# A change to a kernel

A Trainium2 kernel in raw Bass for eight cores. Each change is traced through the code before it is run; then its result is given, and at the end why.

## The inputs

From the reference program:

~~~python
kernel_name = 'mk_hybrid_d1_jaxref_r8_ac3e63'
~~~

The reference program's inputs, by name, type and shape, before any split over the cores:

~~~text
L0_attn_a_x: float32 [16, 512, 128]
L0_attn_a_qkv_w: float32 [128, 384]
L0_attn_a_qkv_b: float32 [384]
L0_attn_a_out_w: float32 [128, 128]
L0_attn_a_out_b: float32 [128]
L0_attn_b_qkv_w: float32 [128, 384]
L0_attn_b_qkv_b: float32 [384]
L0_attn_b_out_w: float32 [128, 128]
L0_attn_b_out_b: float32 [128]
L0_ffn_ln_gamma: float32 [128]
L0_ffn_ln_beta: float32 [128]
L0_ffn_fc1_q: int32 [128, 512]
L0_ffn_fc1_scales: float32 [1, 512]
L0_ffn_fc1_bias: float32 [512]
L0_ffn_fc2_q: int32 [512, 128]
L0_ffn_fc2_scales: float32 [4, 128]
L0_ffn_fc2_bias: float32 [128]
~~~

## The kernel

This version passes the check below.

~~~python
from contextlib import ExitStack
import concourse.bass as bass
from concourse import mybir
from concourse.alu_op_type import AluOpType as ALU
F32 = mybir.dt.float32
BF16 = mybir.dt.bfloat16
I32 = mybir.dt.int32
ACT = mybir.ActivationFunctionType
AX_X = mybir.AxisListType.X
P = 128
CORES = 8
BATCH, TOK, D = 16, 512, 128
SEQS = BATCH // CORES
HEADS, HD = 16, 8
ROT = HD // 2
FF = 512
LAYERS = 2
ITEMS = LAYERS * SEQS
HALVES = 2 * ITEMS
R = TOK // P
HR = R // 2
HT = TOK // 2
FC = FF // P
GROUPS = 4 * HALVES
STEPS = 4 * GROUPS
TERMS = 8
MAX_TERM = TERMS - 1
MAX_PARTS = 4
MAX_ROWS = 4 * MAX_PARTS
VCOLS = 32
VROW = HEADS * VCOLS + VCOLS
SCALE = HD ** -0.5
EPS = 1e-5
PAIRS_SWAPPED = [p ^ ROT for p in range(32)]
VEC_RING, ACT_RING, PBUF = 3, 4, 4
ROPE_ON_VECTOR = (0,)
SUM_ON_VECTOR = (0, 1)
SPLIT_ON_VECTOR = (0, 1)
LOADS = ((0, 2), (2, 4), (4, 8))
PICKED = (0, 2)
PICKS = LOADS[0][1]
WARM_UP = (11, 47)
WARM_STEPS = 11
PART_DMAS = 5
LAG, GAP = 8, 8
MAX_T, O_T = 3.6, 2.85
PV_T = 1.75
V_FIRST = 3.2
BEFORE = {"ln_stat": -1, "ln_in": 1, "x_t": 1.5, "qk": 3.5, "swap": 5.5, "rope": 5.5, "rope_sum": 6.55,
          "split_hi": 9.5, "split_rest": 9.6, "first_parts": 7.7, "split_mid": 10.5, "split_lo": 12.1,
          "other_parts": 12, "stack": 13, "v": 4.5}
BY_ITEM = ("first_parts", "other_parts", "stack")
SECOND_SEQUENCE = (4, 14)
BEHIND = {"x_biased": -6, "attn_t": 2.5, "out": 4, "ln_post": 5.5, "h_t": 8.5, "fc1": 10.5, "fc1_b": 11.5,
          "silu": 11.5, "silu_b": 12.6, "x2_base": 13.5, "fc2": 13.5, "next": 17.5}
SOON = (1, 3)
BEHIND_SOON = {"x_biased": -6, "attn_t": 2, "out": 3, "ln_post": 4, "h_t": 6.5, "fc1": 7.5, "fc1_b": 8.7, "silu": 9.5,
               "silu_b": 10.5, "x2_base": 7, "fc2": 11.5, "next": 12.5}
BEFORE_SOON = {"ln_stat": -0.9, "ln_in": 0.9, "x_t": 3, "qk": 4.2, "swap": 5, "rope": 6.2, "rope_sum": 6.25,
               "split_hi": 9, "split_rest": 9.6, "first_parts": 7.5, "split_mid": 10.6, "split_lo": 11.1,
               "other_parts": 11.5, "stack": 12.5, "v": 10}
def max_step(m):
    return m + (GAP if m >= STEPS // 2 else 0)
def exp_step(e):
    return max_step(e) + LAG
def schedule():
    jobs = []
    def at(time, kind, *index):
        jobs.append((time, len(jobs), (kind,) + index))
    def before(time, kind, u):
        if kind not in BY_ITEM:
            at(time, kind, u)
        elif u % 2:
            at(time, kind, u // 2)
    def gather(time, item):
        for pair in range(PICKS if item in PICKED else 0):
            for side in (1, 0):
                at(time + pair, "pick", item, pair, side)
    at(-50, "warm_up", 0)
    for n, kind in enumerate(BEFORE):
        for u in range(2):
            before(n - 40 if kind != "v" else V_FIRST + u, kind, u)
        if kind == "x_t":
            at(n - 40, "pick_tables")
        if kind == "qk":
            at(n - 40, "warm_up", 1)
    at(-2, "prepare")
    for m in range(WARM_STEPS):
        at(max_step(m) + 0.32, "spin", "before", 2)
    at(max_step(STEPS // 2) + 0.25, "spin", "beside", 10)
    for m in range(STEPS // 2 + 2, STEPS // 2 + GAP):
        at(max_step(m) + 0.32, "spin", "between", 2)
    last = exp_step(STEPS - 1)
    for dt in (0, 1):
        at(last + dt, "spin", "beside", 4)
    for dt, n in ((0.05, 4), (BEHIND_SOON["attn_t"] + 0.15, 3), (BEHIND_SOON["ln_post"] + 2.45, 6),
                  (BEHIND_SOON["h_t"] + 0.15, 2), (BEHIND_SOON["silu"] + 0.05, 2), (BEHIND_SOON["silu_b"] + 0.05, 6)):
        at(last + O_T + dt, "spin", "after", n)
    gather(-0.1, 0)
    for m in range(STEPS):
        at(max_step(m) + 0.3, "max", m)
        at(exp_step(m), "exp", m)
        at(exp_step(m | 1) + PV_T, "pv", m)
    for n in range(GROUPS):
        last = 4 * n + 3
        at(max_step(last) + 0.35, "split_max", n)
        at(max_step(last) + MAX_T, "max_t", n)
        if n % 2:
            at(exp_step(last) + PV_T + 0.05, "o_copy", n // 2)
            at(exp_step(last) + O_T, "o_t", n // 2)
    starts = {2 + n: SECOND_SEQUENCE[n] for n in range(2)}
    for u in range(HALVES):
        t = exp_step(16 * u + 15) + O_T
        behind = BEHIND_SOON if u in SOON else BEHIND
        for kind, dt in behind.items():
            if kind in ("fc1", "silu"):
                at(t + dt + 0.1, kind, u, 0)
            elif kind in ("fc1_b", "silu_b"):
                at(t + dt + 0.1, kind[:-2], u, 1)
            elif kind == "fc2" and u == HALVES - 2:
                at(exp_step(STEPS - 1) + O_T + BEHIND["out"] + 0.2, kind, u)
            elif kind != "next":
                at(t + dt + 0.1, kind, u)
        if u + 4 < HALVES:
            starts[u + 4] = t + behind["next"]
        else:
            at(t + BEHIND["next"] + 10, "store", u)
    for u, t in starts.items():
        for kind, dt in (BEFORE_SOON if u - 4 in SOON else BEFORE).items():
            before(t + dt + 0.1, kind, u)
            if kind == "other_parts" and u % 2:
                gather(t + dt + 0.2, u // 2)
    return [job for _, _, job in sorted(jobs)]
JOBS = schedule()
def places(uses):
    return {use: n for n, use in enumerate(use for job in JOBS for use in uses(job))}
VEC = places(lambda job: [job + (0,), job + (1,)] if job[0] == "max" else
             [job] if job[0] in ("v", "o_t", "out", "fc2") or job[0] == "pick" and job[3] == 0 else [])
ACTQ = places(lambda job: [job + (0,), job + (1,)] if job[0] == "exp" else
              [job] if job[0] in ("x_t", "qk", "max_t", "attn_t", "h_t", "fc1") or job[0] == "pick" and job[3] == 1 else [])
def term_slots(side, n):
    return slice(n, MAX_TERM, 3) if side else slice(3 * n, min(3 * n + 3, MAX_TERM))
def half_of(u):
    item, h = divmod(u, 2)
    return item, item % SEQS, item // SEQS, h
def spread(ap, n):
    return ap.unsqueeze(1).broadcast_to([ap.shape[0], n, ap.shape[1]])
def hybrid_layers(nc, x, w_attn, b_qk, b_v, b_out, gamma, beta, fc1_q, fc1_s, fc1_b, fc2_q, fc2_s, fc2_b,
                  cos_t, sin_t, ident_t, max_row_t, out):
    with ExitStack() as ctx:
        def sb(name, shape, dt=F32):
            return ctx.enter_context(nc.sbuf_tensor(name, shape, dt))
        def ps(name, shape, dt=F32):
            return ctx.enter_context(nc.psum_tensor(name, shape, dt))
        def sem(name):
            return ctx.enter_context(nc.semaphore(name))
        qk_dram = nc.dram_tensor("qk_dram", (2, P, TERMS, TOK), BF16, kind="Internal").ap()
        ident = sb("ident", [P, P])
        ident_bf = sb("ident_bf", [P, P], BF16)
        picker = sb("picker", [P, 2, 3, PICKS, P // TERMS, TERMS], BF16)
        max_row = sb("max_row", [P, 1])
        cos_sb = sb("cos_sb", [P, TOK])
        sin_sb = sb("sin_sb", [P, TOK])
        w_sb = sb("w_sb", [P, LAYERS, 4, D])
        qk_bias = sb("qk_bias", [P, LAYERS, 2])
        v_bias = sb("v_bias", [P, LAYERS, D])
        out_bias = sb("out_bias", [P, LAYERS, D])
        gamma_sb = sb("gamma_sb", [P, 1])
        beta_sb = sb("beta_sb", [P, 1])
        q1_int = sb("q1_int", [P, FF], I32)
        q2_int = sb("q2_int", [P, FC, D], I32)
        s1 = sb("s1", [P, FF])
        s2 = sb("s2", [P, FC, D])
        w1 = sb("w1", [P, FF])
        w2 = sb("w2", [P, FC, D])
        fc1_bias = sb("fc1_bias", [P, FC])
        fc2_bias = sb("fc2_bias", [P, D])
        fc2_bias_half = sb("fc2_bias_half", [P, D])
        neg_half = sb("neg_half", [P, HR])
        fill = sb("fill", [P, 2, HT], BF16)
        x_all = sb("x_all", [P, SEQS, R, D])
        stats_in = sb("stats_in", [P, 2, HR, 6])
        mv_in = sb("mv_in", [P, 2, HR, 2])
        var_in = sb("var_in", [P, 2, HR])
        rstd_in = sb("rstd_in", [P, 2, HR])
        xn = sb("xn", [P, 2, HR, D])
        xnT = sb("xnT", [P, 2, TOK])
        lin = sb("lin", [P, 2, 2, HT])
        swapped = sb("swapped", [P, 2, 2, HT])
        rope_a = sb("rope_a", [P, 2, 2, HT])
        rope_b = sb("rope_b", [P, 2, 2, HT])
        rotated = sb("rotated", [P, 2, 2, HT])
        rest = sb("rest", [P, 2, 2, HT])
        parts = sb("parts", [P, 2, 3, TOK], BF16)
        qk_stack = [sb(f"qk_stack{i}", [P, 2, HEADS // 2, TOK], BF16) for i in range(2)]
        q_stack, k_stack = [[stack[:, side] for stack in qk_stack] for side in range(2)]
        v_sb = [sb(f"v_sb{i}", [P, R, VROW]) for i in range(2)]
        neg_max = sb("neg_max", [P, 2, HR, 2, 2])
        max_parts = sb("max_parts", [P, 2, HR, 2, MAX_PARTS, 2], BF16)
        max_rest = sb("max_rest", [P, HR, 2, 2])
        max_rows = sb("max_rows", [MAX_ROWS, 2, HT], BF16)
        probs = sb("probs", [P, PBUF, 2, 2, HT])
        o_sb = sb("o_sb", [P, 2, HT])
        l_inv = sb("l_inv", [P, 2, HR, 8])
        attn = sb("attn", [P, 2, HR, D])
        attnT = sb("attnT", [P, 2, HT])
        x_biased = sb("x_biased", [P, 2, HR, D])
        x1 = sb("x1", [P, 2, HR, D])
        stats_post = sb("stats_post", [P, 2, HR, 6])
        mv_post = sb("mv_post", [P, 2, HR, 2])
        var_post = sb("var_post", [P, 2, 2, HR])
        rstd_post = sb("rstd_post", [P, 2, 2, HR])
        hn = sb("hn", [P, 2, HR, D])
        h0 = sb("h0", [P, HR, D])
        x1_h0 = sb("x1_h0", [P, HR, D])
        x2_base = sb("x2_base", [P, 2, HR, D])
        hT = sb("hT", [P, 2, HT])
        fc1_y = sb("fc1_y", [P, FC, HT])
        fc1_t = sb("fc1_t", [P, FC, HT])
        act_sb = sb("act_sb", [P, 2, FC, HT])
        vec_bank = [ps(f"vec_bank{i}", [P, TOK]) for i in range(VEC_RING)]
        act_bank = [ps(f"act_bank{i}", [P, TOK]) for i in range(ACT_RING)]
        o_bank = ps("o_bank", [P, TOK])
        ident_loaded = sem("ident_loaded")
        x_loaded = [sem(f"x_loaded{i}") for i in range(SEQS)]
        w_loaded = sem("w_loaded")
        tables_loaded = sem("tables_loaded")
        const_loaded = sem("const_loaded")
        picker_cleared = sem("picker_cleared")
        picker_ready = sem("picker_ready")
        v_cleared = sem("v_cleared")
        pool_setup = sem("pool_setup")
        fill_ready = sem("fill_ready")
        fill_written = sem("fill_written")
        ident_bf_ready = sem("ident_bf_ready")
        ffn_weights = sem("ffn_weights")
        vec_filled = sem("vec_filled")
        vec_read = sem("vec_read")
        act_filled = sem("act_filled")
        act_read = sem("act_read")
        ln_in_stat = sem("ln_in_stat")
        ln_in_rstd = sem("ln_in_rstd")
        xn_ready = sem("xn_ready")
        rope_products = [sem(f"rope_products{i}") for i in range(2)]
        swapped_ready = sem("swapped_ready")
        rope_sum = [sem(f"rope_sum{i}") for i in range(2)]
        qk_hi = [sem(f"qk_hi{i}") for i in range(2)]
        qk_split = [sem(f"qk_split{i}") for i in range(2)]
        parts_written = sem("parts_written")
        k_loaded = [sem(f"k_loaded{i}") for i in range(len(LOADS))]
        q_loaded = [sem(f"q_loaded{i}") for i in range(len(LOADS) + 1)]
        max_split = sem("max_split")
        rows_loaded = [sem(f"rows_loaded{i}") for i in range(2)]
        pv_done = sem("pv_done")
        o_copied = sem("o_copied")
        l_inverted = sem("l_inverted")
        x_biased_done = sem("x_biased_done")
        ln_post_stat = sem("ln_post_stat")
        ln_post_rstd = sem("ln_post_rstd")
        hn_ready = sem("hn_ready")
        x2_base_done = sem("x2_base_done")
        tanh_done = sem("tanh_done")
        silu_done = sem("silu_done")
        stored = sem("stored")
        block = ctx.enter_context(nc.Block())
        N_CONST, N_TABLES = 10, 3
        def x_half(seq, h):
            return x_all[:, seq, HR * h:HR * h + HR, :]
        def flat(ap):
            return ap.rearrange("p r d -> p (r d)")
        def x_ready(eng, u):
            _, seq, layer, _ = half_of(u)
            if layer == 0:
                eng.wait_ge(x_loaded[seq], 16)
            else:
                eng.wait_ge(vec_read, VEC["fc2", u - 4] + 1)
        def loads(i, item):
            gathered = i < len(LOADS) and LOADS[i][0] < PICKS
            return sum(not (gathered and n in PICKED) for n in range(item + 1))
        def stack_free(eng, item):
            if item >= 2:
                eng.wait_ge(act_filled, ACTQ["exp", 32 * (item - 1) - 1, 1] + 1)
        def v_heads(i):
            halves = v_sb[i][:, :, :].rearrange("p r (o x) -> p r o x", o=2)[:, :, :, 0:HEADS // 2 * VCOLS]
            return halves.rearrange("p r o (m c) -> p r o m c", c=VCOLS)
        def part(u, n):
            return parts[:, :, n, HT * (u % 2):HT * (u % 2) + HT]
        def rope(eng, u):
            h = u % 2
            cols = slice(HT * h, HT * h + HT)
            if u == 0:
                eng.wait_ge(tables_loaded, 16 * N_TABLES)
            eng.wait_ge(act_read, ACTQ["qk", u] + 1)
            if u >= 2:
                eng.wait_ge(rope_sum[h], u // 2)
            eng.tensor_tensor(rope_a[:, h], lin[:, h], spread(cos_sb[:, cols], 2), ALU.mult).then_inc(rope_products[h], 1)
            eng.wait_ge(swapped_ready, u + 1)
            eng.tensor_tensor(rope_b[:, h], swapped[:, h], spread(sin_sb[:, cols], 2), ALU.mult)\
                .then_inc(rope_products[h], 1)
        def rope_add(eng, u):
            h = u % 2
            eng.wait_ge(rope_products[h], 2 * (u // 2) + 2)
            if u >= 2:
                eng.wait_ge(qk_split[h], 3 * (u // 2))
            eng.tensor_tensor(rotated[:, h], rope_a[:, h], rope_b[:, h], ALU.add).then_inc(rope_sum[h], 1)
        def split_rest(eng, u):
            h = u % 2
            eng.wait_ge(qk_hi[h], u // 2 + 1)
            eng.tensor_tensor(rest[:, h], rotated[:, h], part(u, 0), ALU.subtract).then_inc(qk_split[h], 1)
        def split_lo(eng, u):
            h = u % 2
            eng.wait_ge(qk_split[h], 3 * (u // 2) + 2)
            eng.tensor_tensor(part(u, 2), rest[:, h], part(u, 1), ALU.subtract).then_inc(qk_split[h], 1)
        @block.sync
        def _(sp):
            def query_part_out(n, t, m):
                sp.dma_start(qk_dram[0, :, t:t + m, :], parts[:, 0, n:n + 1].to_broadcast([P, m, TOK]))\
                    .then_inc(parts_written, 16)
            def first_parts_out(item):
                if item:
                    for i, loaded in enumerate(k_loaded):
                        sp.wait_ge(loaded, 16 * loads(i, item - 1))
                    for i, loaded in enumerate(q_loaded):
                        sp.wait_ge(loaded, 16 * loads(i, item - 1))
                for hi in qk_hi:
                    sp.wait_ge(hi, item + 1)
                query_part_out(0, 0, 3)
                sp.dma_start(qk_dram[1, :, 6, :], parts[:, 1, 0]).then_inc(parts_written, 16)
            def other_parts_out(item):
                for split in qk_split:
                    sp.wait_ge(split, 3 * item + 2)
                query_part_out(1, 3, 3)
                for split in qk_split:
                    sp.wait_ge(split, 3 * item + 3)
                sp.dma_start(qk_dram[1, :, 0:6, :].rearrange("p (o n) t -> p o (n t)", o=2),
                             parts[:, 1].rearrange("p n t -> p (n t)").unsqueeze(1).broadcast_to([P, 2, 3 * TOK]))\
                    .then_inc(parts_written, 16)
                query_part_out(2, 6, 1)
            def stack_in(item):
                if item == 0:
                    sp.wait_ge(fill_written, 32)
                stack_free(sp, item)
                sp.wait_ge(parts_written, 16 * PART_DMAS * (item + 1))
                src = qk_dram.rearrange("w (p s d) t n -> (s d t) w p n", s=2, d=HD)
                stack = qk_stack[item % 2]
                low, high = slice(0, HT), slice(HT, TOK)
                picked = PICKS if item in PICKED else 0
                for i, (first, end) in enumerate(LOADS):
                    if first < picked:
                        continue
                    sp.dma_start(stack[:, 1, first:end, :], src[:, 1, first:end, :]).then_inc(k_loaded[i], 16)
                    sp.dma_start(stack[:, 0, first:end, low], src[:, 0, first:end, low]).then_inc(q_loaded[i], 16)
                sp.dma_start(stack[:, 0, picked:, high], src[:, 0, picked:, high]).then_inc(q_loaded[len(LOADS)], 16)
            sp.dma_start(x_all[:, 0].rearrange("p r d -> p (r d)"), x[0]).then_inc(x_loaded[0], 16)
            sp.dma_start(ident[:, :], ident_t).then_inc(ident_loaded, 16)
            sp.dma_start(w_sb[:, 0], w_attn[0]).then_inc(w_loaded, 16)
            sp.dma_start(qk_bias[:, :, :], b_qk.rearrange("l k w -> k l w")).then_inc(w_loaded, 16)
            sp.dma_start(cos_sb[:, :], cos_t).then_inc(tables_loaded, 16)
            sp.dma_start(sin_sb[:, :], sin_t).then_inc(tables_loaded, 16)
            sp.dma_start(max_row[:, :], max_row_t).then_inc(tables_loaded, 16)
            sp.dma_start(v_bias[:, :, :].rearrange("p l n -> p (l n)"), b_v.to_broadcast([P, LAYERS * D]))\
                .then_inc(w_loaded, 16)
            sp.wait_ge(fill_ready, 2)
            for s in range(2):
                sp.dma_start(qk_dram[s, :, MAX_TERM, :].rearrange("p (h n) -> p h n", h=2), spread(fill[:, s, :], 2))\
                    .then_inc(fill_written, 16)
            for seq in range(1, SEQS):
                sp.dma_start(x_all[:, seq].rearrange("p r d -> p (r d)"), x[seq]).then_inc(x_loaded[seq], 16)
            for layer in range(1, LAYERS):
                sp.dma_start(w_sb[:, layer], w_attn[layer]).then_inc(const_loaded, 16)
            for dst, src in (
                (out_bias[:, :, :].rearrange("p l n -> p (l n)"), b_out.to_broadcast([P, LAYERS * D])),
                (q1_int[:, :], fc1_q), (s1[:, :], fc1_s.to_broadcast([P, FF])),
                (q2_int[:, :, :], fc2_q.rearrange("(c p) n -> p c n", p=P)),
                (s2[:, :, :].rearrange("p c n -> p (c n)"), fc2_s.to_broadcast([P, FF])),
                (fc1_bias[:, :], fc1_b), (fc2_bias[:, :], fc2_b.to_broadcast([P, D])),
                (gamma_sb[:, :], gamma), (beta_sb[:, :], beta),
            ):
                sp.dma_start(dst, src).then_inc(const_loaded, 16)
            for job in JOBS:
                kind, u = job[0], job[1] if len(job) > 1 else None
                if kind == "first_parts":
                    first_parts_out(u)
                elif kind == "other_parts":
                    other_parts_out(u)
                elif kind == "stack":
                    stack_in(u)
                elif kind == "store":
                    _, seq, _, h = half_of(u)
                    sp.wait_ge(vec_read, VEC["fc2", u] + 1)
                    sp.dma_start(out[seq, :, HT * h:HT * h + HT], flat(x_half(seq, h))).then_inc(stored, 16)
            sp.wait_ge(stored, 16 * HALVES // LAYERS)
        @block.tensor
        def _(pe):
            def vec_slot(job):
                n = VEC[job]
                if n >= VEC_RING:
                    pe.wait_ge(vec_read, n + 1 - VEC_RING)
                return vec_bank[n % VEC_RING]
            def act_slot(use):
                n = ACTQ[use]
                if n >= ACT_RING:
                    pe.wait_ge(act_read, n + 1 - ACT_RING)
                return act_bank[n % ACT_RING]
            def transpose_half(dst, src):
                for r in range(HR):
                    mm = nc.tensor.transpose(dst[:, r * P:(r + 1) * P], src[:, r, :], ident[:, :])
                return mm
            def score_max(m):
                item, qt, a, g = m // 32, 2 * (m // 16 % 2) + m // 2 % 2, m % 2, m // 4 % 4
                for i, (first, _) in enumerate(LOADS):
                    if m % 32 == 2 * first and not (item in PICKED and first < PICKS):
                        pe.wait_ge(k_loaded[i], 16 * loads(i, item))
                        pe.wait_ge(q_loaded[i], 16 * loads(i, item))
                if m % 32 == 16:
                    pe.wait_ge(q_loaded[len(LOADS)], 16 * (item + 1))
                if item in PICKED and m % 32 < PICKS:
                    pe.wait_ge(act_read, ACTQ["pick", item, m % 32, 1] + 1)
                    pe.wait_ge(vec_read, VEC["pick", item, m % 32, 0] + 1)
                for s in range(2):
                    rows = slice(64 * s, 64 * s + 64)
                    nc.tensor.matmul(vec_slot(("max", m, s))[:, :], q_stack[item % 2][rows, 2 * g + a, qt * P:(qt + 1) * P],
                                     k_stack[item % 2][rows, 2 * g + a, :], start=True, stop=True).then_inc(vec_filled, 1)
            def score_exp(e):
                item, h, g, kc, n = e // 32, e // 16 % 2, e // 4 % 4, e % 4, e // 4
                if kc == 0:
                    pe.wait_ge(rows_loaded[n % 2], 16 * (n // 2 + 1))
                banks = [act_slot(("exp", e, s)) for s in range(2)]
                for a in range(2):
                    for s in range(2):
                        rows = slice(64 * s, 64 * s + 64)
                        mm = nc.tensor.matmul(banks[s][:, a * HT:(a + 1) * HT],
                                              k_stack[item % 2][rows, 2 * g + a, kc * P:(kc + 1) * P],
                                              q_stack[item % 2][rows, 2 * g + a, h * HT:(h + 1) * HT],
                                              start=True, stop=True)
                        if a == 1:
                            mm.then_inc(act_filled, 1)
            def weighted_sum(e):
                item, g, kc, n = e // 32, e // 4 % 4, e % 4, e // 4
                if e % 32 == 0:
                    pe.wait_ge(vec_read, VEC["v", 2 * item + 1] + 1)
                odd = n % 2
                if kc == 0 and not odd and n:
                    pe.wait_ge(o_copied, n // 2)
                pe.wait_ge(act_read, ACTQ["exp", e, 1] + 1)
                for a in range(2):
                    for s in range(2):
                        j = 2 * a + s
                        col = HEADS // 2 * VCOLS * odd + VCOLS * (4 * (g // 2) + j)
                        mm = nc.tensor.matmul(o_bank[32 * j:32 * j + 32, 0:HT], v_sb[item % 2][:, kc, col:col + VCOLS],
                                              probs[:, e % PBUF, s, a, :], start=kc == 0 and not odd,
                                              stop=kc == R - 1 and odd == 1)
                mm.then_inc(pv_done, 1)
            for job in JOBS:
                kind, u = job[0], job[1] if len(job) > 1 else None
                if kind == "warm_up":
                    pe.wait_ge(fill_ready, 2)
                    if u:
                        pe.wait_ge(act_read, ACTQ["qk", 1] + 1)
                    for _ in range(WARM_UP[u]):
                        nc.tensor.matmul(o_bank[:, :], fill[:, 0, 0:P], fill[:, :, :].rearrange("p s n -> p (s n)"),
                                         start=True, stop=True)
                elif kind == "spin":
                    _, place, count = job
                    if place == "between":
                        pe.wait_ge(o_copied, GROUPS // 4)
                    elif place == "after":
                        pe.wait_ge(o_copied, GROUPS // 2)
                    for _ in range(count):
                        if place == "beside":
                            nc.tensor.matmul(o_bank[:, HT:TOK], fill[:, 0, 0:P], fill[:, 0, :], start=False, stop=False,
                                             skip_group_check=True)
                        else:
                            nc.tensor.matmul(o_bank[:, :], fill[:, 0, 0:P], fill[:, :, :].rearrange("p s n -> p (s n)"),
                                             start=True, stop=True)
                elif kind == "pick":
                    _, item, pair, side = job
                    if job == ("pick", PICKED[0], 0, 1):
                        pe.wait_ge(picker_ready, 6)
                    for split in qk_split:
                        pe.wait_ge(split, 3 * (item + 1))
                    bank = act_slot(job) if side else vec_slot(job)
                    for n in range(3):
                        mm = nc.tensor.matmul(bank[:, :], picker[:, side, n, pair].rearrange("p a t -> p (a t)"),
                                              parts[:, side, n, :], start=n == 0, stop=n == 2)
                    mm.then_inc(act_filled if side else vec_filled, 1)
                elif kind == "max":
                    score_max(u)
                elif kind == "exp":
                    score_exp(u)
                elif kind == "pv":
                    weighted_sum(u)
                elif kind == "max_t":
                    if u == 0:
                        pe.wait_ge(ident_bf_ready, 1)
                    pe.wait_ge(max_split, 4 * (u + 1))
                    bank = act_slot(job)[:, 0:HT // 2].bitcast(BF16)
                    for r in range(HR):
                        mm = nc.tensor.transpose(bank[0:MAX_ROWS, r * P:(r + 1) * P],
                                                 max_parts[:, u % 2, r].rearrange("p s n a -> p (s n a)"), ident_bf[:, :])
                    mm.then_inc(act_filled, 1)
                elif kind == "o_t":
                    pe.wait_ge(o_copied, u + 1)
                    bank = vec_slot(job)
                    for r in range(HR):
                        mm = nc.tensor.transpose(bank[:, r * P:(r + 1) * P], o_sb[:, u % 2, r * P:(r + 1) * P],
                                                 ident[:, :])
                    mm.then_inc(vec_filled, 1)
                elif kind == "x_t":
                    if u == 0:
                        pe.wait_ge(ident_loaded, 16)
                    pe.wait_ge(xn_ready, u + 1)
                    transpose_half(act_slot(job), xn[:, u % 2]).then_inc(act_filled, 1)
                elif kind == "qk":
                    item, _, layer, h = half_of(u)
                    if item == 0:
                        pe.wait_ge(w_loaded, 48)
                    elif item == SEQS:
                        pe.wait_ge(const_loaded, 16 * N_CONST)
                    pe.wait_ge(act_read, ACTQ["x_t", u] + 1)
                    bank = act_slot(job)
                    for i in range(2):
                        mm = nc.tensor.matmul(bank[:, i * HT:(i + 1) * HT], w_sb[:, layer, i, :],
                                              xnT[:, item % 2, h * HT:(h + 1) * HT], start=True, stop=True)
                    mm.then_inc(act_filled, 1)
                elif kind == "v":
                    item, _, layer, h = half_of(u)
                    bank = vec_slot(job)
                    for r in range(HR):
                        t = (HR * h + r) * P
                        mm = nc.tensor.matmul(bank[:, r * P:(r + 1) * P], xnT[:, item % 2, t:t + P],
                                              w_sb[:, layer, 2, :], start=True, stop=True)
                    mm.then_inc(vec_filled, 1)
                elif kind == "attn_t":
                    pe.wait_ge(vec_read, VEC["o_t", 2 * u + 1] + 1)
                    transpose_half(act_slot(job), attn[:, u % 2]).then_inc(act_filled, 1)
                elif kind == "out":
                    _, _, layer, _ = half_of(u)
                    pe.wait_ge(act_read, ACTQ["attn_t", u] + 1)
                    bank = vec_slot(job)
                    for r in range(HR):
                        mm = nc.tensor.matmul(bank[:, r * P:(r + 1) * P], attnT[:, u % 2, r * P:(r + 1) * P],
                                              w_sb[:, layer, 3, :], start=True, stop=True)
                    mm.then_inc(vec_filled, 1)
                elif kind == "h_t":
                    pe.wait_ge(hn_ready, u + 1)
                    transpose_half(act_slot(job), hn[:, u % 2]).then_inc(act_filled, 1)
                elif kind == "fc1":
                    if u == 0:
                        pe.wait_ge(ffn_weights, 4)
                    pe.wait_ge(act_read, ACTQ["h_t", u] + 1)
                    bank = act_slot(job)
                    for i in range(2):
                        c = 2 * job[2] + i
                        mm = nc.tensor.matmul(bank[:, i * HT:(i + 1) * HT], w1[:, c * P:(c + 1) * P], hT[:, u % 2, :],
                                              start=True, stop=True)
                    mm.then_inc(act_filled, 1)
                elif kind == "fc2":
                    pe.wait_ge(silu_done, 2 * (u + 1))
                    bank = vec_slot(job)
                    for r in range(HR):
                        for c in range(FC):
                            mm = nc.tensor.matmul(bank[:, r * P:(r + 1) * P], act_sb[:, u % 2, c, r * P:(r + 1) * P],
                                                  w2[:, c, :], start=c == 0, stop=c == FC - 1)
                    mm.then_inc(vec_filled, 1)
        @block.scalar
        def _(act):
            for job in JOBS:
                kind, u = job[0], job[1] if len(job) > 1 else None
                if job in ACTQ:
                    act.wait_ge(act_filled, ACTQ[job] + 1)
                if kind == "exp":
                    if u >= PBUF:
                        act.wait_ge(pv_done, u + 1 - PBUF)
                    for s in range(2):
                        n = ACTQ["exp", u, s]
                        act.wait_ge(act_filled, n + 1)
                        nc.scalar.activation(probs[:, u % PBUF, s].rearrange("p a n -> p (a n)"),
                                             act_bank[n % ACT_RING][:, :], ACT.Exp, scale=SCALE).then_inc(act_read, 1)
                elif kind == "max_t":
                    if u >= 2:
                        act.wait_ge(rows_loaded[u % 2], 16 * (u // 2))
                    bank = act_bank[ACTQ[job] % ACT_RING][:, 0:HT // 2].bitcast(BF16)
                    nc.scalar.copy(max_rows[:, u % 2, :], bank[0:MAX_ROWS, :]).then_inc(act_read, 1)
                    half, g = divmod(u, 4)
                    item, _, _, h = half_of(half)
                    act.wait_ge(act_read, ACTQ[job] + 1)
                    act.dma_start(q_stack[item % 2][MAX_TERM::2 * TERMS, 2 * g:2 * g + 2, HT * h:HT * h + HT],
                                  max_rows[:, u % 2, :]).then_inc(rows_loaded[u % 2], 16)
                elif kind == "o_copy":
                    act.wait_ge(pv_done, 8 * (u + 1))
                    if u >= 2:
                        act.wait_ge(vec_filled, VEC["o_t", u - 2] + 1)
                    nc.scalar.copy(o_sb[:, u % 2, :], o_bank[:, 0:HT]).then_inc(o_copied, 1)
                elif kind == "x_t":
                    item, _, _, h = half_of(u)
                    if u >= 4:
                        act.wait_ge(vec_filled, VEC["v", u - 4] + 1)
                    nc.scalar.copy(xnT[:, item % 2, h * HT:(h + 1) * HT], act_bank[ACTQ[job] % ACT_RING][:, 0:HT])\
                        .then_inc(act_read, 1)
                elif kind == "qk":
                    _, _, layer, _ = half_of(u)
                    if u == 0:
                        act.wait_ge(w_loaded, 48)
                    if u >= 2:
                        act.wait_ge(rope_products[u % 2], 2 * (u // 2))
                    bank = act_bank[ACTQ[job] % ACT_RING]
                    for i in range(2):
                        ev = nc.scalar.activation(lin[:, u % 2, i, :], bank[:, i * HT:(i + 1) * HT], ACT.Identity,
                                                  bias=qk_bias[:, layer, i:i + 1])
                    ev.then_inc(act_read, 1)
                elif kind == "pick" and job[3] == 1:
                    _, item, pair, _ = job
                    if item == PICKED[0]:
                        act.wait_ge(tables_loaded, 16 * N_TABLES)
                    stack_free(act, item)
                    nc.scalar.activation(k_stack[item % 2][:, pair, :], act_bank[ACTQ[job] % ACT_RING][:, :], ACT.Identity,
                                         bias=max_row[:, 0:1]).then_inc(act_read, 1)
                elif kind == "split_hi":
                    if u >= 2 and u // 2 - 1 in PICKED:
                        act.wait_ge(act_filled, ACTQ["pick", u // 2 - 1, PICKS - 1, 1] + 1)
                        act.wait_ge(vec_filled, VEC["pick", u // 2 - 1, PICKS - 1, 0] + 1)
                    if u >= 2:
                        act.wait_ge(parts_written, 16 * PART_DMAS * (u // 2))
                    act.wait_ge(rope_sum[u % 2], u // 2 + 1)
                    nc.scalar.copy(part(u, 0), rotated[:, u % 2]).then_inc(qk_hi[u % 2], 1)
                elif kind == "attn_t":
                    if u >= 2:
                        act.wait_ge(vec_filled, VEC["out", u - 2] + 1)
                    nc.scalar.copy(attnT[:, u % 2, :], act_bank[ACTQ[job] % ACT_RING][:, 0:HT]).then_inc(act_read, 1)
                elif kind == "h_t":
                    if u == 0:
                        act.wait_ge(const_loaded, 16 * N_CONST)
                    if u >= 2:
                        act.wait_ge(act_filled, ACTQ["fc1", u - 2, 1] + 1)
                    nc.scalar.activation(hT[:, u % 2, :], act_bank[ACTQ[job] % ACT_RING][:, 0:HT], ACT.Identity,
                                         bias=beta_sb[:, 0:1], scale=gamma_sb[:, 0:1]).then_inc(act_read, 1)
                elif kind == "fc1":
                    pair = slice(2 * job[2], 2 * job[2] + 2)
                    if u:
                        act.wait_ge(silu_done, 2 * (u - 1) + job[2] + 1)
                    bank = act_bank[ACTQ[job] % ACT_RING]
                    for i in range(2):
                        c = 2 * job[2] + i
                        ev = nc.scalar.activation(fc1_y[:, c, :], bank[:, i * HT:(i + 1) * HT], ACT.Identity,
                                                  bias=fc1_bias[:, c:c + 1])
                    ev.then_inc(act_read, 1)
                    act.wait_ge(act_read, ACTQ[job] + 1)
                    nc.scalar.activation(fc1_t[:, pair, :], fc1_y[:, pair, :], ACT.Tanh, scale=0.5).then_inc(tanh_done, 1)
        @block.vector
        def _(dve):
            nc.vector.memset(fill[:, 0, :], 0.0).then_inc(fill_ready, 1)
            nc.vector.memset(fill[:, 1, :], 1.0).then_inc(fill_ready, 1)
            def ln_stats(stats, mean_var, src, u, stat):
                for r in range(HR):
                    st = nc.vector.bn_stats(stats[:, u % 2, r, :], src[:, r, :])
                st.then_inc(stat, 1)
                dve.wait_ge(stat, 2 * u + 1)
                for r in range(HR):
                    ag = nc.vector.bn_aggr(mean_var[:, u % 2, r, :], stats[:, u % 2, r, :])
                ag.then_inc(stat, 1)
            for job in JOBS:
                kind, u = job[0], job[1] if len(job) > 1 else None
                bank = None
                if job in VEC:
                    dve.wait_ge(vec_filled, VEC[job] + 1)
                    bank = vec_bank[VEC[job] % VEC_RING]
                if kind == "max":
                    n, qt, a = u // 4, u // 2 % 2, u % 2
                    if u % 4 == 0 and n >= 2:
                        dve.wait_ge(max_split, 4 * (n - 1))
                    for s in range(2):
                        place = VEC["max", u, s]
                        dve.wait_ge(vec_filled, place + 1)
                        nc.vector.tensor_reduce(neg_max[:, n % 2, qt, s:s + 1, a], vec_bank[place % VEC_RING][:, :], AX_X,
                                                ALU.max, negate=True).then_inc(vec_read, 1)
                elif kind == "pick" and job[3] == 0:
                    _, item, pair, _ = job
                    stack_free(dve, item)
                    nc.vector.tensor_copy(q_stack[item % 2][:, pair, :], bank[:, :]).then_inc(vec_read, 1)
                elif kind == "pick_tables":
                    dve.wait_ge(ident_loaded, 16)
                    dve.wait_ge(picker_cleared, 1)
                    for side in range(2):
                        for n in range(3):
                            dst = picker[:, side, n, :, :, term_slots(side, n)]
                            nc.vector.tensor_copy(dst, ident[:, 0:PICKS * P // TERMS].rearrange("p (a w) -> p a w", a=PICKS)
                                                  .unsqueeze(3).broadcast_to(list(dst.shape))).then_inc(picker_ready, 1)
                elif kind == "v":
                    item, _, layer, h = half_of(u)
                    if u == 0:
                        dve.wait_ge(v_cleared, 4)
                        dve.wait_ge(w_loaded, 48)
                    if item >= 2:
                        dve.wait_ge(pv_done, 32 * (item - 1))
                    for r in range(HR):
                        ev = nc.vector.tensor_tensor(
                            v_heads(item % 2)[:, HR * h + r, :, :, 0:HD],
                            bank[:, r * P:(r + 1) * P].rearrange("p (o m d) -> p o m d", o=2, d=HD),
                            v_bias[:, layer, :].rearrange("p (o m d) -> p o m d", o=2, d=HD), ALU.add)
                    ev.then_inc(vec_read, 1)
                elif kind == "o_t":
                    half, g = divmod(u, 2)
                    rows = bank[:, 0:HT].rearrange("p (r j c) -> p r j c", r=HR, c=VCOLS // 2)
                    if g == 0 and half >= 2:
                        dve.wait_ge(act_filled, ACTQ["attn_t", half - 2] + 1)
                    nc.vector.reciprocal(l_inv[:, u % 2], rows[:, :, :, HD]).then_inc(l_inverted, 1)
                    dve.wait_ge(l_inverted, u + 1)
                    nc.vector.tensor_tensor(
                        attn[:, half % 2, :, 64 * g:64 * g + 64].rearrange("p r (j d) -> p r j d", d=HD),
                        rows[:, :, :, 0:HD], l_inv[:, u % 2].unsqueeze(3).broadcast_to([P, HR, 8, HD]), ALU.mult)\
                        .then_inc(vec_read, 1)
                elif kind == "out":
                    dve.wait_ge(x_biased_done, u + 1)
                    if u >= 2:
                        dve.wait_ge(x2_base_done, 3 * (u - 1))
                    nc.vector.tensor_tensor(flat(x1[:, u % 2]), bank[:, 0:HT], flat(x_biased[:, u % 2]), ALU.add)\
                        .then_inc(vec_read, 1)
                    dve.wait_ge(vec_read, VEC[job] + 1)
                    ln_stats(stats_post, mv_post, x1[:, u % 2], u, ln_post_stat)
                elif kind == "ln_post":
                    dve.wait_ge(ln_post_rstd, 4 * u + 2)
                    if u >= 2:
                        dve.wait_ge(act_filled, ACTQ["h_t", u - 2] + 1)
                    for r in range(HR):
                        nm = nc.vector.tensor_scalar(hn[:, u % 2, r, :], x1[:, u % 2, r, :], mv_post[:, u % 2, r, 0:1],
                                                     rstd_post[:, u % 2, 1, r:r + 1], ALU.subtract, ALU.mult)
                    nm.then_inc(hn_ready, 1)
                elif kind == "silu":
                    i = job[2]
                    pair = slice(2 * i, 2 * i + 2)
                    dve.wait_ge(tanh_done, 2 * u + i + 1)
                    if i == 0 and u >= 2:
                        dve.wait_ge(vec_filled, VEC["fc2", u - 2] + 1)
                    nc.vector.scalar_tensor_tensor(
                        out=act_sb[:, u % 2, pair, :].rearrange("p c n -> p (c n)"),
                        in0=fc1_t[:, pair, :].rearrange("p c n -> p (c n)"), scalar=1.0,
                        in1=fc1_y[:, pair, :].rearrange("p c n -> p (c n)"),
                        op0=ALU.add, op1=ALU.mult).then_inc(silu_done, 1)
                elif kind == "fc2":
                    _, seq, _, h = half_of(u)
                    dve.wait_ge(x2_base_done, 3 * (u + 1))
                    nc.vector.tensor_tensor(flat(x_half(seq, h)), bank[:, 0:HT], flat(x2_base[:, u % 2]), ALU.add)\
                        .then_inc(vec_read, 1)
                elif kind == "ln_stat":
                    _, seq, _, h = half_of(u)
                    x_ready(dve, u)
                    if u >= 2:
                        dve.wait_ge(xn_ready, u - 1)
                    ln_stats(stats_in, mv_in, x_half(seq, h), u, ln_in_stat)
                elif kind == "ln_in":
                    _, seq, _, h = half_of(u)
                    dve.wait_ge(ln_in_rstd, 2 * (u + 1))
                    if u >= 2:
                        dve.wait_ge(act_filled, ACTQ["x_t", u - 2] + 1)
                    for r in range(HR):
                        nm = nc.vector.tensor_scalar(xn[:, u % 2, r, :], x_all[:, seq, HR * h + r, :],
                                                     mv_in[:, u % 2, r, 0:1], rstd_in[:, u % 2, r:r + 1],
                                                     ALU.subtract, ALU.mult)
                    nm.then_inc(xn_ready, 1)
                elif kind == "swap":
                    h = u % 2
                    dve.wait_ge(act_read, ACTQ["qk", u] + 1)
                    if u >= 2:
                        dve.wait_ge(rope_products[h], 2 * (u // 2))
                    nc.vector.stream_shuffle(swapped[:, h].rearrange("p w t -> p (w t)"),
                                             lin[:, h].rearrange("p w t -> p (w t)"), PAIRS_SWAPPED)\
                        .then_inc(swapped_ready, 1)
                elif kind == "split_mid":
                    h = u % 2
                    dve.wait_ge(qk_split[h], 3 * (u // 2) + 1)
                    nc.vector.tensor_copy(part(u, 1), rest[:, h]).then_inc(qk_split[h], 1)
                elif kind == "rope" and u in ROPE_ON_VECTOR:
                    rope(nc.vector, u)
                elif kind == "rope_sum" and u in SUM_ON_VECTOR:
                    rope_add(nc.vector, u)
                elif kind == "split_rest" and u in SPLIT_ON_VECTOR:
                    split_rest(nc.vector, u)
                elif kind == "split_lo" and u in SPLIT_ON_VECTOR:
                    split_lo(nc.vector, u)
                elif kind == "prepare":
                    dve.wait_ge(ident_loaded, 16)
                    nc.vector.tensor_copy(ident_bf[:, :], ident[:, :]).then_inc(ident_bf_ready, 1)
        @block.gpsimd
        def _(pool):
            nc.gpsimd.memset(neg_half[:, :], -0.5).then_inc(pool_setup, 1)
            nc.gpsimd.memset(picker[:, :, :, :, :, :], 0.0).then_inc(picker_cleared, 1)
            for i in range(2):
                nc.gpsimd.memset(max_parts[:, i, :, :, MAX_PARTS - 1, :], 0.0).then_inc(pool_setup, 1)
            pool.wait_ge(pool_setup, 3)
            def clear_v():
                for i in range(2):
                    nc.gpsimd.memset(v_sb[i][:, :, :], 0.0).then_inc(v_cleared, 1)
                pool.wait_ge(v_cleared, 2)
                for i in range(2):
                    for o in range(2):
                        ones = nc.gpsimd.memset(v_heads(i)[:, :, o, :, HD:HD + 1], 1.0)
                    ones.then_inc(v_cleared, 1)
            for job in JOBS:
                kind, u = job[0], job[1] if len(job) > 1 else None
                if kind == "ln_stat":
                    pool.wait_ge(ln_in_stat, 2 * (u + 1))
                    if u >= 2:
                        pool.wait_ge(xn_ready, u - 1)
                    nc.gpsimd.tensor_scalar(var_in[:, u % 2], mv_in[:, u % 2, :, 1], EPS, None, ALU.add)\
                        .then_inc(ln_in_rstd, 1)
                    pool.wait_ge(ln_in_rstd, 2 * u + 1)
                    nc.gpsimd.tensor_tensor(rstd_in[:, u % 2], var_in[:, u % 2], neg_half[:, :], ALU.pow)\
                        .then_inc(ln_in_rstd, 1)
                    if u == 1:
                        clear_v()
                elif kind == "rope" and u not in ROPE_ON_VECTOR:
                    rope(nc.gpsimd, u)
                elif kind == "rope_sum" and u not in SUM_ON_VECTOR:
                    rope_add(nc.gpsimd, u)
                elif kind == "split_rest" and u not in SPLIT_ON_VECTOR:
                    split_rest(nc.gpsimd, u)
                elif kind == "split_lo" and u not in SPLIT_ON_VECTOR:
                    split_lo(nc.gpsimd, u)
                elif kind == "prepare":
                    pool.wait_ge(const_loaded, 16 * N_CONST)
                    nc.gpsimd.tensor_scalar(w1[:, :], q1_int[:, :], -128.0, None, ALU.add).then_inc(ffn_weights, 1)
                    nc.gpsimd.tensor_scalar(w2[:, :, :], q2_int[:, :, :], -128.0, 0.25, ALU.add, ALU.mult)\
                        .then_inc(ffn_weights, 1)
                    nc.gpsimd.tensor_scalar(fc2_bias_half[:, :], fc2_bias[:, :], 0.5, None, ALU.mult)
                    pool.wait_ge(ffn_weights, 2)
                    nc.gpsimd.tensor_tensor(w1[:, :], w1[:, :], s1[:, :], ALU.mult).then_inc(ffn_weights, 1)
                    nc.gpsimd.tensor_tensor(w2[:, :, :], w2[:, :, :], s2[:, :, :], ALU.mult).then_inc(ffn_weights, 1)
                elif kind == "split_max":
                    n = 4 * u
                    part, whole = max_parts[:, u % 2], neg_max[:, u % 2]
                    pool.wait_ge(vec_read, VEC["max", n + 3, 1] + 1)
                    if u >= 2:
                        pool.wait_ge(act_filled, ACTQ["max_t", u - 2] + 1)
                    nc.gpsimd.tensor_copy(part[:, :, :, 0, :], whole).then_inc(max_split, 1)
                    pool.wait_ge(max_split, n + 1)
                    nc.gpsimd.tensor_tensor(max_rest[:, :, :, :], whole, part[:, :, :, 0, :], ALU.subtract)\
                        .then_inc(max_split, 1)
                    pool.wait_ge(max_split, n + 2)
                    nc.gpsimd.tensor_copy(part[:, :, :, 1, :], max_rest[:, :, :, :]).then_inc(max_split, 1)
                    pool.wait_ge(max_split, n + 3)
                    nc.gpsimd.tensor_tensor(part[:, :, :, 2, :], max_rest[:, :, :, :], part[:, :, :, 1, :],
                                            ALU.subtract).then_inc(max_split, 1)
                elif kind == "x_biased":
                    _, seq, layer, h = half_of(u)
                    if u == 0:
                        pool.wait_ge(const_loaded, 16 * N_CONST)
                    x_ready(pool, u)
                    if u >= 2:
                        pool.wait_ge(vec_read, VEC["out", u - 2] + 1)
                    nc.gpsimd.tensor_tensor(x_biased[:, u % 2], x_half(seq, h), spread(out_bias[:, layer, :], HR), ALU.add)\
                        .then_inc(x_biased_done, 1)
                elif kind == "ln_post":
                    var, terms = mv_post[:, u % 2, :, 1], var_post[:, u % 2]
                    pool.wait_ge(ln_post_stat, 2 * (u + 1))
                    nc.gpsimd.tensor_scalar(terms[:, 1], var, 1.0 + EPS, EPS * EPS, ALU.mult, ALU.add)\
                        .then_inc(ln_post_rstd, 1)
                    pool.wait_ge(ln_post_rstd, 4 * u + 1)
                    nc.gpsimd.tensor_tensor(rstd_post[:, u % 2, 1], terms[:, 1], neg_half[:, :], ALU.pow)\
                        .then_inc(ln_post_rstd, 1)
                    nc.gpsimd.tensor_scalar(terms[:, 0], var, EPS, None, ALU.add).then_inc(ln_post_rstd, 1)
                    pool.wait_ge(ln_post_rstd, 4 * u + 3)
                    nc.gpsimd.tensor_tensor(rstd_post[:, u % 2, 0], terms[:, 0], neg_half[:, :], ALU.pow)\
                        .then_inc(ln_post_rstd, 1)
                elif kind == "x2_base":
                    if u == 0:
                        pool.wait_ge(ffn_weights, 4)
                    pool.wait_ge(ln_post_rstd, 4 * (u + 1))
                    for r in range(HR):
                        nm = nc.gpsimd.tensor_scalar(h0[:, r, :], x1[:, u % 2, r, :], mv_post[:, u % 2, r, 0:1],
                                                     rstd_post[:, u % 2, 0, r:r + 1], ALU.subtract, ALU.mult)
                    nm.then_inc(x2_base_done, 1)
                    pool.wait_ge(x2_base_done, 3 * u + 1)
                    nc.gpsimd.tensor_tensor(x1_h0[:, :, :], x1[:, u % 2], h0[:, :, :], ALU.add).then_inc(x2_base_done, 1)
                    pool.wait_ge(x2_base_done, 3 * u + 2)
                    if u >= 2:
                        pool.wait_ge(vec_read, VEC["fc2", u - 2] + 1)
                    nc.gpsimd.tensor_tensor(x2_base[:, u % 2], x1_h0[:, :, :], spread(fc2_bias_half[:, :], HR), ALU.add)\
                        .then_inc(x2_base_done, 1)
def kernel(**inputs):
    import numpy as np
    from concourse import bacc
    from concourse.bass_utils import run_bass_kernel_spmd
    a = {n: np.asarray(v) for n, v in inputs.items()}
    cols = (np.arange(HEADS)[:, None] * HD + np.concatenate([np.arange(i, HD, 2) for i in range(2)])[None]).ravel()
    heads = np.arange(HEADS).reshape(2, 2, 4)
    v_cols = (heads.transpose(1, 0, 2).reshape(HEADS, 1) * HD + np.arange(HD)[None]).ravel()
    o_rows = (heads.transpose(0, 2, 1).reshape(HEADS, 1) * HD + np.arange(HD)[None]).ravel()
    w_attn, b_qk, b_v, b_out = [], [], [], []
    for n in ("L0_attn_a", "L0_attn_b"):
        w, wo, b = a[f"{n}_qkv_w"], a[f"{n}_out_w"], a[f"{n}_qkv_b"]
        q, k, v = w[:, 0:D], w[:, D:2 * D], w[:, 2 * D:3 * D]
        w_attn.append(np.stack([q[:, cols], k[:, cols], v[:, v_cols], wo[o_rows]], axis=1))
        b_qk.append(np.stack([b[0:D][cols], b[D:2 * D][cols]], axis=1))
        b_v.append(b[2 * D:3 * D][v_cols])
        b_out.append(a[f"{n}_out_b"])
    freqs = (np.float32(10000.0) ** (np.arange(0, HD, 2.0, dtype=np.float32) / HD)).astype(np.float32)
    angles = np.arange(TOK, dtype=np.float32)[:, None] * freqs[None, :]
    order = (np.arange(P)[None, :] * R + np.arange(R)[:, None]).ravel()
    cos, sin = np.cos(angles)[order].T, np.sin(angles)[order].T
    cos_t = np.tile(np.concatenate([cos, cos]), (HEADS, 1)).astype(np.float32)
    sin_t = np.tile(np.concatenate([-sin, sin]), (HEADS, 1)).astype(np.float32)
    x = a["L0_attn_a_x"].reshape(CORES, SEQS, P, R * D)
    shared = {
        "w_attn": np.stack(w_attn), "b_qk": np.stack(b_qk), "b_v": np.concatenate(b_v)[None], "b_out": np.concatenate(b_out)[None],
        "gamma": a["L0_ffn_ln_gamma"].reshape(D, 1), "beta": a["L0_ffn_ln_beta"].reshape(D, 1),
        "fc1_q": a["L0_ffn_fc1_q"], "fc1_s": a["L0_ffn_fc1_scales"].reshape(1, FF),
        "fc1_b": a["L0_ffn_fc1_bias"].reshape(FC, P).T,
        "fc2_q": a["L0_ffn_fc2_q"], "fc2_s": a["L0_ffn_fc2_scales"].reshape(1, FC * D),
        "fc2_b": a["L0_ffn_fc2_bias"].reshape(1, D),
        "cos_t": cos_t, "sin_t": sin_t, "ident_t": np.eye(P, dtype=np.float32),
        "max_row_t": (np.arange(P) % TERMS == MAX_TERM).astype(np.float32)[:, None],
    }
    shared = {f"in_{n}": np.ascontiguousarray(v) for n, v in shared.items()}
    maps = [{"in_x": np.ascontiguousarray(x[core]), **shared} for core in range(CORES)]
    nc = bacc.Bacc("TRN2", target_bir_lowering=False, num_devices=1)
    args = [nc.dram_tensor(n, v.shape, mybir.dt.from_np(v.dtype), kind="ExternalInput").ap() for n, v in maps[0].items()]
    args.append(nc.dram_tensor("out_0", (SEQS, P, R * D), F32, kind="ExternalOutput").ap())
    nc.disable_value_cache = True
    hybrid_layers(nc, *args)
    r = run_bass_kernel_spmd(nc, maps, core_ids=list(range(CORES)))
    return np.concatenate([res["out_0"] for res in r.results]).reshape(BATCH, TOK, D)
~~~

## The check

Each version is built for the chip and then run in the instruction-level simulator with its race detector on. The run must end, and the outputs must be finite and agree with the reference within bounds. A version can fail by a data race, a semaphore race, a deadlock, NaN or inf, wrong values, a read of memory that it has not written, or a refusal by the build. The simulator fills memory that was never written with NaN and refuses most reads of bytes that still belong to an earlier tile.

## Change 1, to the kernel above

~~~diff
--- before.py
+++ after.py
@@ -42,8 +42,8 @@
 WARM_UP = (11, 47)
 WARM_STEPS = 11
 PART_DMAS = 5
-LAG, GAP = 8, 8
-MAX_T, O_T = 3.6, 2.85
+LAG, GAP = 9, 10
+MAX_T, O_T = 2.6, 2.85
 PV_T = 1.75
 V_FIRST = 3.2
 BEFORE = {"ln_stat": -1, "ln_in": 1, "x_t": 1.5, "qk": 3.5, "swap": 5.5, "rope": 5.5, "rope_sum": 6.55,
@@ -88,8 +88,9 @@
     for m in range(WARM_STEPS):
         at(max_step(m) + 0.32, "spin", "before", 2)
     at(max_step(STEPS // 2) + 0.25, "spin", "beside", 10)
-    for m in range(STEPS // 2 + 2, STEPS // 2 + GAP):
-        at(max_step(m) + 0.32, "spin", "between", 2)
+    for m in range(STEPS // 2, STEPS // 2 + LAG):
+        if max_step(m) > exp_step(STEPS // 2 - 1) + PV_T:
+            at(max_step(m) + 0.32, "spin", "between", 2)
     last = exp_step(STEPS - 1)
     for dt in (0, 1):
         at(last + dt, "spin", "beside", 4)
~~~

### Trace

1. Hunks in order.
 - `LAG, GAP = 9, 10` moves every `exp`, `pv`, `o_copy`, `o_t` and follow-on job, and shifts steps 64..127. It reorders all five queues and renumbers VEC and ACTQ.
 - `MAX_T` 2.6 moves the `max_t` jobs: act_bank slots, `max_rows`, `rows_loaded`.
 - The "between" loop now runs over m = 64..72 under a time condition, and writes all of `o_bank`.
 - The "beside" line just above it is unedited, but its time depends on GAP. It writes `o_bank[:, HT:TOK]`.

2. Constants: ITEMS 4, HALVES 8, GROUPS 32, STEPS 128. `max_step(m)` is m below 64 and m+10 from 64. `exp_step` adds 9. So exp(0) is at 9, exp(63) at 72, exp(64) at 83 and exp(127) at 146.

3. Does the earlier `max_t` outrun its producer? Group n: max(4n+3) at 4n+3.3, `split_max` at 4n+3.35, `max_t` at 4n+5.6, first exp at 4n+9. PE holds `max_split >= 4*(u+1)`. ACT waits `rows_loaded[u % 2] >= 16*(u//2)` before overwriting `max_rows`, so no two DMAs are in flight on one of those semaphores. `score_exp` waits `16 * (n // 2 + 1)`. For n=0, 15 and 31 these are 16, 128 and 256, all produced earlier in the job order.

4. Renumbering: VEC and ACTQ are built from the same JOBS that every engine walks, and the ring waits use those numbers. Uses and numbers still match.

5. Do the half-item starts cause a cycle? starts[4] = 26.85+17.5 = 44.35, starts[5] = 42.85+12.5 = 55.35, starts[6] = 58.85+17.5 = 76.35, starts[7] = 74.85+12.5 = 87.35. Item 2: `split_lo` of half 5 is at 66.55, picks at 67.05 and 68.05, stack at 67.95, max(64) at 74. Item 3's stack is at 99.95, before max(96) at 106. Vector's v(4) is at 48.95 and needs `pv_done` 32, given at 41.75; v(6) is at 80.95 and needs 64, given at 73.75. Every producer comes first; no cycle shows.

6. "Between" spins: the condition is max_step(m) > 72+1.75 = 73.75, true for m=64 (74) through 72 (82). Times are 74.32 to 82.32. PE waits `o_copied >= GROUPS // 4`, which is 8. Copy 7 is at 73.8 and needs `pv_done` 64, given by pv(63) at 73.75, ahead in PE order. The next accumulation, pv(64), is at 75+9+1.75+... with GAP: exp_step(65) = 84, so 85.75. The spins neither deadlock nor land inside an accumulation.

7. "Beside" spin: `at(max_step(STEPS // 2) + 0.25, "spin", "beside", 10)` is now at 74.25. Previously it was 72+0.25 = 72.25, with pv(63) at 71+1.75 = 72.75, so these matmuls came before the last PVs. Now pv(62) and pv(63) at 73.75 precede it, and `o_copy` 7 sits at 73.8. The order has flipped.

8. Does anything hold PE until that copy ends? The spin branch waits on `o_copied` only for "between" and "after"; "beside" issues `nc.tensor.matmul(o_bank[:, HT:TOK], ...)` with no wait. PE jobs from 73.75 to 74.25: half 2's fc2 was at 72.45; half 3's `attn_t` is at 76.95; half 6's `x_t` is at 77.95; o_t(7), which waits `o_copied` 8, is at 74.85; max(64) is at 74.3. None lies between. The last earlier `o_copied` wait is pv(56)'s, value 7.

9. ACT executes `nc.scalar.copy(o_sb[:, u % 2, :], o_bank[:, 0:HT])` once `pv_done` reaches 64, exactly when PE proceeds to the ten matmuls. Do disjoint columns save it? `o_bank` is [P, 512] fp32, 2 KiB, one bank. The Trainium skill's PSUM page states that a TensorE write and a ScalarE read in one bank and quadrant collide even at disjoint columns. The spin spans all 128 partitions. The access is unordered.

10. Other spins: the "before" ones end at 10.32, ahead of pv(0) at 11.75. The tail "beside" ones at 146 and 147 precede pv(126) and pv(127) at 147.75; copy 14 is covered by pv(120)'s wait. The "after" ones wait for 16 copies. These stay ordered.

11. Values: the moved spin multiplies zero weights with `start=False` in columns no reader uses, so arithmetic in the model is not disturbed.

12. Weighing: the rest of the schedule holds, while the mid-run spin writes the bank that ACT is copying, with no semaphore between them on any schedule. The forecast is a data race of the PSUM bank kind at `o_copy` 7 against "beside".

Verdict before the run: it fails with a data race (chance of passing: 9 in 100).

### Result

The version failed with a data race.

~~~text
PsumBankConflict: PSUM bank conflict (core 0): Activation READ(o_bank) and the earlier PE WRITE(o_bank) both use PSUM bank 7, partitions 0-31, and nothing orders them: the earlier instruction is PE instruction #890 and engine Activation is only synchronized with PE instructions through #880.
Prior Instruction I-1572 :  PE Matmult out=[dt.float32@o_bank_set+256:[[512, 128], [1, 256]]] in=[dt.bfloat16@fill_set:[[512, 128], [1, 256]], dt.bfloat16@fill_set:[[512, 128], [1, 128]]] start_tensor_calc=False stop_tensor_calc=False tile_size=(128, 128) tile_position=(0, 0) 
Current Instruction I-3446 : ACT TensorCopy wait:S[vec_filled]>=135 out=[dt.float32@o_sb_set+256:[[512, 128], [1, 256]]] in=[dt.float32@o_bank_set:[[512, 128], [1, 256]]]  update:S[o_copied]++1
  Fi
~~~

## Trying a fix

Steps 7 to 9 already found this: Activation's read of `o_bank` is `o_copy` 7 (`o_sb` + 256, `vec_filled` 135), and PE instruction #890 is the last of the ten "beside" matmuls past #880, the last PE instruction that Activation is synchronized with.

~~~diff
--- before.py
+++ after.py
@@ -88,5 +88,5 @@
     for m in range(WARM_STEPS):
         at(max_step(m) + 0.32, "spin", "before", 2)
-    at(max_step(STEPS // 2) + 0.25, "spin", "beside", 10)
+    at(exp_step(STEPS // 2 - 1) + 0.25, "spin", "beside", 10)
     for m in range(STEPS // 2, STEPS // 2 + LAG):
         if max_step(m) > exp_step(STEPS // 2 - 1) + PV_T:
~~~

The ten matmuls move to 72.25, after pv(61) at 71.75 and before pv(62) and pv(63) at 73.75. The `pv_done` count of 64 then covers them for `o_copy` 7, and the wait at pv(56) covers copy 6. They add zeros in columns 256 to 511, with `start=False`, so open sums stay intact. Ring numbers do not move. The remaining risk is a second fault in the renumbered schedule that the conflict at copy 7 hid. Chance of passing: 90 in 100.

The patched version passed the check.

The pass confirms that moving the ten "beside" matmuls ahead of pv(63) removes the conflict; the patched version was not run on a chip. The patch cures the fault and keeps every value of the change. It gives up the spin's place just before max(64), two job units later. The order still rests on job times, as at the tail "beside" spins. Leaving the spin at 74.25 and giving it an `o_copied` wait for 8 is another place to mend, not run here; at 72.25 that wait would deadlock, because copy 7 needs pv(63), which comes later in PE's order.

## Why change 1 failed

The rule is in both the message and the Trainium skill's PSUM page: engines collide per bank and quadrant, even on disjoint columns. Before the change the spin at 72.25 preceded pv(63) at 72.75, and matmuls complete in program order, so `pv_done` covered it.

On a chip the two accesses could overlap, and the skill page reports the collision error and wrong data for a ScalarE read overlapping a TensorE write. This kernel on a chip: not run.

The trace in hindsight. Steps 7 to 9 decided it: the flipped job times, the missing `o_copied` wait, and the bank rule at disjoint columns. The deciding times, 74.25 against 73.75, hold, as does the last earlier PE wait on `o_copied`, value 7 at pv(56). The starts 44.35, 55.35, 76.35 and 87.35 and the tail spins at 146 and 147 also hold. Step 1 says too much with "reorders all five queues": SP's jobs, the parts, the stacks and the stores, keep their order, and only their times move. No second fault showed in the patched version. Step 6's "between" spins, cleared by their `o_copied` wait, are not in the message; in the patched version they still run from 74.32 to 82.32, before pv(64) at 85.75.

To carry over. When schedule constants move in a kernel that orders engines by job time, recompute every job that touches a shared PSUM bank without a wait of its own. Check that it still precedes the instruction whose semaphore releases the other engine's access, or that it follows a wait for that access to end, even when the columns are disjoint.
